# A change to a kernel

A Trainium2 kernel in Tile for eight cores. Each change is traced through the code before it is run; then its result is given, and at the end why.

## The inputs

From the reference program:

~~~python
kernel_name = 'mk_xattn_ffn_d1_seqx_r4_1bffce'
~~~

The reference program's inputs, by name, type and shape, before any split over the cores:

~~~text
x: bfloat16 [16, 128, 256]
ctx_1024: bfloat16 [16, 128, 256]
L0_xattn_Wq: bfloat16 [256, 256]
L0_xattn_bq: bfloat16 [256]
L0_xattn_Wk: bfloat16 [256, 256]
L0_xattn_bk: bfloat16 [256]
L0_xattn_Wv: bfloat16 [256, 256]
L0_xattn_bv: bfloat16 [256]
L0_xattn_Wo: bfloat16 [256, 256]
L0_xattn_bo: bfloat16 [256]
L0_ffn_wr: bfloat16 [256, 8]
L0_ffn_br: bfloat16 [8]
L0_ffn_w1: bfloat16 [8, 256, 1024]
L0_ffn_b1: bfloat16 [8, 1024]
L0_ffn_w2: bfloat16 [8, 1024, 256]
L0_ffn_b2: bfloat16 [8, 256]
~~~

## The kernel

This version passes the check below.

~~~python
import ml_dtypes
import numpy as np
from concourse import mybir
import concourse.bass as bass
AF = mybir.ActivationFunctionType
ALU = mybir.AluOpType
AX = mybir.AxisListType
BF = mybir.dt.bfloat16
F32 = mybir.dt.float32
I32 = mybir.dt.int32
U32 = mybir.dt.uint32
GROUPS = [list(range(8))]
CORES = ("core_a", "core_b", "hbm")
EPS = 1e-5
CAP = 128
NTOK = 512
WIDE = 1792 + CAP
def input_shard_spec():
    return {"x": (CORES, None, None), "ctx_1024": (CORES, None, None)}
def _consts():
    triu = np.triu(np.ones((128, 128), np.float32), 1)
    iota = np.tile(np.arange(256, dtype=np.float32), (128, 1))
    esel = np.zeros((128, 4, 128), np.float32)
    for g in range(4):
        for j in range(4):
            esel[32 * g + j, j, :] = 1.0
    return np.concatenate([triu, iota, esel.reshape(128, 512)], axis=1)
def kernel(tc, ins, outs):
    nc = tc.nc
    x, ctx = ins["x"], ins["ctx_1024"]
    w1, w2 = ins["L0_ffn_w1"], ins["L0_ffn_w2"]
    out = outs[0]
    ctab = nc.inline_tensor(_consts().astype(ml_dtypes.bfloat16), name="ctab")
    with tc.sbuf_pool(name="sb", bufs=1) as sb, tc.psum_pool(name="ps", bufs=1) as pp:
        def T(shape, dt, name):
            return sb.tile(shape, dt, name=name)
        def P(k, shape, dt, name):
            return pp.tile(shape, dt, name=name, tag=f"p{k}")
        xs = T([128, 2, 256], BF, "xs")
        cs = T([128, 2, 256], BF, "cs")
        cst = T([128, 896], BF, "cst")
        wt = {n: T([128, 2, 256], BF, "w" + n) for n in "qkvo"}
        ld = {n: ins["L0_xattn_W" + n][:, :].rearrange("(c p) i -> p c i", p=128) for n in "qkvo"}
        nc.sync.dma_start(out=xs[:], in_=x[:, :, :].rearrange("b p h -> p b h"))
        nc.sync.dma_start(out=wt["k"][:], in_=ld["k"])
        nc.sync.dma_start(out=cs[:], in_=ctx[:, :, :].rearrange("b p h -> p b h"))
        nc.sync.dma_start(out=wt["q"][:], in_=ld["q"])
        rows = T([8, 4, 32], BF, "rows")
        nc.vector.memset(rows[:], 0.0)
        nc.sync.dma_start(out=rows[0:4, :, 0:16], in_=ins["L0_xattn_bq"][:].rearrange("(j g d) -> j g d", g=4, d=16))
        nc.sync.dma_start(out=rows[4:8, :, 0:16], in_=ins["L0_xattn_bk"][:].rearrange("(j g d) -> j g d", g=4, d=16))
        nc.sync.dma_start(out=wt["v"][:], in_=ld["v"])
        nc.sync.dma_start(out=wt["o"][:], in_=ld["o"])
        brow = T([128, 2, 256], BF, "brow")
        brr = T([128, 8], BF, "brr")
        nc.vector.memset(brow[:], 0.0)
        nc.vector.memset(brr[:], 0.0)
        nc.sync.dma_start(out=brow[0:1, 0, :], in_=ins["L0_xattn_bv"][:].unsqueeze(0))
        nc.sync.dma_start(out=cst[:], in_=ctab[:, :])
        nc.sync.dma_start(out=brow[0:1, 1, :], in_=ins["L0_xattn_bo"][:].unsqueeze(0))
        nc.sync.dma_start(out=brr[0:1, :], in_=ins["L0_ffn_br"][:].unsqueeze(0))
        wr = T([128, 2, 8], BF, "wr")
        nc.sync.dma_start(out=wr[:], in_=ins["L0_ffn_wr"][:, :].rearrange("(c p) e -> p c e", p=128))
        spid = nc.sync.partition_id()
        b12 = T([10, 128], BF, "b12")
        w1s = T([128, 2, 1024], BF, "w1s")
        w2s = T([128, 8, 256], BF, "w2s")
        nc.sync.dma_start(out=w1s[:], in_=w1[bass.ds(spid, 1), :, :].rearrange("e (k p) f -> p (e k) f", p=128))
        nc.sync.dma_start(out=w2s[:], in_=w2[bass.ds(spid, 1), :, :].rearrange("e (k p) h -> p (e k) h", p=128))
        nc.sync.dma_start(out=b12[0:8, :], in_=ins["L0_ffn_b1"][bass.ds(spid, 1), :].rearrange("e (f p) -> (e f) p", p=128))
        nc.sync.dma_start(out=b12[8:10, :], in_=ins["L0_ffn_b2"][bass.ds(spid, 1), :].rearrange("e (f p) -> (e f) p", p=128))
        triu = cst[:, 0:128]
        iota = cst[:, 128:384]
        esel = cst[:, 384:896].rearrange("p (j k) -> p j k", j=4)
        ones = T([128, 256], BF, "ones")
        nc.vector.memset(ones[:], 1.0)
        ident = T([128, 128], BF, "ident")
        nc.gpsimd.affine_select(ident[:], ones[:, 0:128], pattern=[[1, 128]], compare_op=ALU.is_equal, fill=0.0, base=0, channel_multiplier=-1)
        mhalf = T([128, 2], F32, "mhalf")
        nc.gpsimd.memset(mhalf[:], -0.5)
        tiny = T([128, 1], F32, "tiny")
        nc.scalar.activation(tiny[:], ones[:, 0:1], AF.Exp)
        wtp = {}
        for n in "kq":
            wtp[n] = T([128, 2, 16, 32], BF, "wtp" + n)
            (nc.vector if n == "k" else nc.gpsimd).memset(wtp[n][:], 0.0)
        vp = T([128, 2, 16, 17], BF, "vp")
        mneg = T([128, 2, 128], BF, "mneg")
        wtt = {n: T([128, 2, 256], BF, "wtt" + n) for n in "vo"}
        def warm(k, n, name):
            ps = P(k, [128, 256], F32, name)
            for _ in range(n):
                nc.tensor.matmul(ps[:], ones[:, 0:128], ones[:], start=True, stop=True)
        warm(7, 14, "warm0")
        mva = T([128, 2, 2], F32, "mva")
        rsa = T([128, 2], F32, "rsa")
        for b in range(2):
            st = T([128, 6], F32, f"sta{b}")
            nc.vector.bn_stats(st[:], xs[:, b, :])
            nc.vector.bn_aggr(mva[:, b, :], st[:])
        nc.vector.tensor_scalar(rsa[:], mva[:, :, 1], EPS, None, op0=ALU.add)
        nc.gpsimd.tensor_tensor(rsa[:], rsa[:], mhalf[:], op=ALU.pow)
        nc.gpsimd.memset(mneg[:], 0.0)
        nc.gpsimd.memset(vp[:, :, :, 16:17], 1.0)
        xn = T([128, 2, 256], BF, "xn")
        def transp(src, k, name):
            ps = P(k, [128, 2, 256], BF, "tp" + name)
            for ic in range(2):
                for oc in range(2):
                    nc.tensor.transpose(ps[:, ic, oc * 128:(oc + 1) * 128], src[:, oc, ic * 128:(ic + 1) * 128], ident[:])
            return ps
        def padded(ps):
            return ps[:].rearrange("p c (h d) -> p (c h) d", d=16)
        xnT = T([128, 2, 256], BF, "xnT")
        ctT = T([128, 2, 256], BF, "ctT")
        qT = T([128, 4, 256], BF, "qT")
        kT = T([128, 4, 256], BF, "kT")
        ps = transp(wt["k"], 0, "k")
        nc.scalar.copy(wtp["k"][:].rearrange("p c h d -> p (c h) d")[:, :, 0:16], padded(ps))
        ps = transp(cs, 1, "c")
        nc.vector.tensor_copy(ctT[:], ps[:])
        ps = transp(wt["q"], 2, "q")
        nc.scalar.copy(wtp["q"][:].rearrange("p c h d -> p (c h) d")[:, :, 0:16], padded(ps))
        bps = P(7, [128, 8], BF, "bps")
        nc.tensor.transpose(bps[:], rows[:].rearrange("p g d -> p (g d)"), ident[0:8, 0:8])
        bqk = T([128, 8], F32, "bqk")
        nc.vector.tensor_copy(bqk[:], bps[:])
        bq4 = T([128, 4], F32, "bq4")
        nc.vector.tensor_scalar(bq4[:], bqk[:, 0:4], 0.25, None, op0=ALU.mult)
        for b in range(2):
            nc.vector.tensor_scalar(xn[:, b, :], xs[:, b, :], mva[:, b, 0:1], rsa[:, b:b + 1], op0=ALU.subtract, op1=ALU.mult)
        ps = transp(xn, 3, "x")
        nc.vector.tensor_copy(xnT[:], ps[:])
        def proj(n, act, banks):
            res = []
            for jj in range(2):
                ps = P(banks[jj], [128, 2, 256], F32, f"pr{n}{jj}")
                for j2 in range(2):
                    j = jj * 2 + j2
                    for ic in range(2):
                        nc.tensor.matmul(ps[:, j2, :], wtp[n][:, ic, 4 * j:4 * j + 4, :].rearrange("p h d -> p (h d)"), act[:, ic, :], start=(ic == 0), stop=(ic == 1))
                res.append(ps)
            return res
        pk = proj("k", ctT, (6, 7))
        for j in range(4):
            nc.scalar.activation(kT[:, j, :], pk[j // 2][:, j % 2, :], AF.Identity, bias=bqk[:, 4 + j:5 + j])
        pq = proj("q", xnT, (0, 1))
        for j in range(4):
            src = pq[j // 2][:, j % 2, :]
            if j % 2:
                nc.scalar.activation(qT[:, j, :], src, AF.Identity, bias=bq4[:, j:j + 1], scale=0.25)
            else:
                nc.vector.tensor_scalar(qT[:, j, :], src, bqk[:, j:j + 1], 0.25, op0=ALU.add, op1=ALU.mult)
        def scores(b):
            tb = slice(b * 128, (b + 1) * 128)
            for g in range(4):
                s = P(2 + g, [128, 4, 128], F32, f"S{b}{g}")
                r = slice(32 * g, 32 * g + 16)
                for j in range(4):
                    nc.tensor.matmul(s[:, j, :], qT[r, j, tb], kT[r, j, tb], start=True, stop=True)
                nc.vector.tensor_reduce(mneg[:, b, 32 * g:32 * g + 4], s[:], axis=AX.X, op=ALU.max, negate=True)
        pr = T([128, 2, 4, 4, 128], BF, "pr")
        def probs(b, banks, mb):
            tb = slice(b * 128, (b + 1) * 128)
            mtp = P(mb, [128, 128], BF, f"mtp{b}")
            nc.tensor.transpose(mtp[:], mneg[:, b, :], ident[:])
            mT = T([128, 128], BF, f"mT{b}")
            nc.vector.tensor_copy(mT[:], mtp[:])
            for g in range(4):
                s = P(banks[g], [128, 4, 128], F32, f"T{b}{g}")
                r = slice(32 * g, 32 * g + 16)
                r4 = slice(32 * g, 32 * g + 4)
                for j in range(4):
                    nc.tensor.matmul(s[:, j, :], kT[r, j, tb], qT[r, j, tb], start=True, stop=False)
                    nc.tensor.matmul(s[:, j, :], esel[r4, j, :], mT[r4, :], start=False, stop=True)
                nc.scalar.activation(pr[:, b, g, :, :], s[:], AF.Exp)
        scores(0)
        ps = transp(wt["v"], 6, "v")
        nc.scalar.copy(wtt["v"][:], ps[:])
        ps = transp(wt["o"], 7, "o")
        nc.scalar.copy(wtt["o"][:], ps[:])
        for b in range(2):
            ps = P(b, [128, 256], F32, f"V{b}")
            for ic in range(2):
                nc.tensor.matmul(ps[:], ctT[:, ic, b * 128:(b + 1) * 128], wtt["v"][:, ic, :], start=(ic == 0), stop=False)
            nc.tensor.matmul(ps[:], ones[:, 0:128], brow[:, 0, :], start=False, stop=True)
            nc.scalar.copy(vp[:, b, :, 0:16], ps[:].rearrange("p (h d) -> p h d", d=16))
        rps = P(6, [128, 2, 8], F32, "rps")
        for c in range(2):
            nc.tensor.matmul(rps[:, 0, :], ones[:, 0:128], wr[:, c, :], start=(c == 0), stop=(c == 1))
        nc.tensor.matmul(rps[:, 1, :], ones[:, 0:128], brr[:], start=True, stop=True)
        rcst = T([128, 2, 8], F32, "rcst")
        nc.scalar.copy(rcst[:], rps[:])
        probs(0, (0, 1, 7, 0), 6)
        scores(1)
        probs(1, (2, 3, 4, 5), 6)
        geluw = T([128, 1], F32, "geluw")
        nc.scalar.activation(geluw[:], tiny[:], AF.Gelu)
        x1 = T([128, 2, 256], F32, "x1")
        xn2 = T([128, 2, 256], BF, "xn2")
        oneh = T([128, 2, 8], BF, "oneh")
        lt = T([128, 2, 8], BF, "lt")
        for b in range(2):
            kav, kot, kat, kaT, ksc = ((1, 7, 0, 1, 7), (6, 2, 3, 4, 5))[b]
            av = P(kav, [128, 16, 17], F32, f"av{b}")
            for g in range(4):
                for j in range(4):
                    nc.tensor.matmul(av[:, 4 * j + g, :], pr[:, b, g, j, :], vp[:, b, 4 * j + g, :], start=True, stop=True)
            rc = T([128, 16], F32, f"rc{b}")
            nc.vector.reciprocal(rc[:], av[:, :, 16])
            ob = T([128, 16, 16], BF, f"ob{b}")
            nc.vector.tensor_tensor(ob[:], av[:, :, 0:16], rc[:].unsqueeze(2).broadcast_to([128, 16, 16]), op=ALU.mult)
            obf = ob[:].rearrange("p h d -> p (h d)")
            otp = P(kot, [128, 2, 128], BF, f"otp{b}")
            for c in range(2):
                nc.tensor.transpose(otp[:, c, :], obf[:, c * 128:(c + 1) * 128], ident[:])
            oT = T([128, 2, 128], BF, f"oT{b}")
            nc.vector.tensor_copy(oT[:], otp[:])
            at = P(kat, [128, 256], F32, f"at{b}")
            nc.tensor.matmul(at[:], ident[:], xs[:, b, :], start=True, stop=False)
            nc.tensor.matmul(at[:], ones[:, 0:128], brow[:, 1, :], start=False, stop=False)
            for c in range(2):
                nc.tensor.matmul(at[:], oT[:, c, :], wtt["o"][:, c, :], start=False, stop=(c == 1))
            aT = P(kaT, [128, 2, 128], F32, f"aT{b}")
            for h in range(2):
                hs = slice(h * 128, (h + 1) * 128)
                nc.tensor.matmul(aT[:, h, :], xs[:, b, hs], ident[:], start=True, stop=False)
                nc.tensor.matmul(aT[:, h, :], brow[:, 1, hs], ones[:, 0:128], start=False, stop=False)
                for c in range(2):
                    nc.tensor.matmul(aT[:, h, :], wtt["o"][:, c, hs], oT[:, c, :], start=False, stop=(c == 1))
            st = T([128, 6], F32, f"stb{b}")
            mv = T([128, 2], F32, f"mvb{b}")
            rs = T([128, 1], F32, f"rsb{b}")
            nm = T([128, 1], F32, f"nmb{b}")
            nc.vector.bn_stats(st[:], at[:])
            nc.vector.bn_aggr(mv[:], st[:])
            nc.vector.tensor_scalar(rs[:], mv[:, 1:2], EPS, None, op0=ALU.add)
            nc.gpsimd.tensor_tensor(rs[:], rs[:], mhalf[:, 0:1], op=ALU.pow)
            hi = T([128, 2, 128], BF, f"hi{b}")
            lo = T([128, 2, 128], BF, f"lo{b}")
            nc.scalar.copy(hi[:], aT[:])
            nc.vector.tensor_tensor(lo[:], aT[:], hi[:], op=ALU.subtract)
            sc = P(ksc, [128, 8], F32, f"sc{b}")
            for c in range(2):
                nc.tensor.matmul(sc[:], hi[:, c, :], wr[:, c, :], start=(c == 0), stop=False)
            for c in range(2):
                nc.tensor.matmul(sc[:], lo[:, c, :], wr[:, c, :], start=False, stop=(c == 1))
            nc.vector.tensor_scalar(nm[:], mv[:, 0:1], rs[:, 0:1], -1.0, op0=ALU.mult, op1=ALU.mult)
            nc.scalar.activation(xn2[:, b, :], at[:], AF.Identity, bias=nm[:, 0:1], scale=rs[:, 0:1])
            sb8 = T([128, 8], F32, f"sb8{b}")
            nc.vector.scalar_tensor_tensor(sb8[:], rcst[:, 0, :], nm[:, 0:1], rcst[:, 1, :], op0=ALU.mult, op1=ALU.add)
            s8 = T([128, 8], F32, f"s8{b}")
            nc.vector.scalar_tensor_tensor(s8[:], sc[:], rs[:, 0:1], sb8[:], op0=ALU.mult, op1=ALU.add)
            m8 = T([128, 8], F32, f"m8{b}")
            i8 = T([128, 8], U32, f"i8{b}")
            nc.vector.max(m8[:], s8[:])
            nc.vector.max_index(i8[:], m8[:], s8[:])
            nc.vector.tensor_scalar(lt[:, b, :], iota[:, 0:8], i8[:, 0:1], None, op0=ALU.is_gt)
            nc.vector.tensor_scalar(oneh[:, b, :], iota[:, 0:8], i8[:, 0:1], None, op0=ALU.is_equal)
            nc.scalar.copy(x1[:, b, :], at[:])
        stp = P(0, [128, 8], F32, "stp")
        for b in range(2):
            nc.tensor.matmul(stp[:], ones[:, 0:128], lt[:, b, :], start=(b == 0), stop=(b == 1))
        starts = T([128, 9], F32, "starts")
        nc.vector.memset(starts[:, 8:9], 256.0)
        nc.scalar.copy(starts[:, 0:8], stp[:])
        metas = T([128, 8, 9], F32, "metas")
        with tc.collective(replica_groups=GROUPS, shared_outs=[metas[:]], sems=1, stream="meta") as cc:
            inc = cc.remote_dma_broadcast_einops(metas[:], starts[:], remote_sem=cc.sems[0], repeat="R p f -> S p R f")
            cc.wait_inc(cc.sems[0], inc, acquire=[metas[:]])
        sel = T([128, 2, 256], BF, "sel")
        for b in range(2):
            cum = P((1, 7)[b], [128, 8], F32, f"cum{b}")
            nc.tensor.matmul(cum[:], triu, oneh[:, b, :], start=True, stop=False)
            if b:
                nc.tensor.matmul(cum[:], ones[:, 0:128], oneh[:, 0, :], start=False, stop=False)
            for b2 in range(2):
                nc.tensor.matmul(cum[:], ones[:, 0:128], lt[:, b2, :], start=False, stop=(b2 == 1))
            dj = T([128, 8], F32, f"dj{b}")
            ds = T([128, 1], F32, f"ds{b}")
            nc.vector.scalar_tensor_tensor(dj[:], cum[:], 1.0, oneh[:, b, :], op0=ALU.mult, op1=ALU.mult, accum_out=ds[:])
            nc.vector.tensor_scalar(sel[:, b, :], iota, ds[:, 0:1], None, op0=ALU.is_equal)
        xst = T([128, 2, 256], BF, "xst")
        for hc in range(2):
            xsp = P((6, 2)[hc], [128, 256], F32, f"xsp{hc}")
            for b in range(2):
                nc.tensor.matmul(xsp[:], xn2[:, b, hc * 128:(hc + 1) * 128], sel[:, b, :], start=(b == 0), stop=(b == 1))
            if hc:
                nc.scalar.copy(xst[:, hc, :], xsp[:])
            else:
                nc.vector.tensor_copy(xst[:, hc, :], xsp[:])
        recv = T([128, 8 * 512 + 128], BF, "recv")
        nc.gpsimd.memset(recv[:, 8 * 512:], 0.0)
        rv = recv[:, 0:4096].rearrange("p (r f) -> p r f", r=8)
        with tc.collective(replica_groups=GROUPS, shared_outs=[rv], sems=1, stream="disp") as cc:
            inc = cc.remote_dma_broadcast_einops(rv, xst[:].rearrange("p a b -> p (a b)"), remote_sem=cc.sems[0], repeat="R p f -> S p R f")
            cc.wait_inc(cc.sems[0], inc, acquire=[rv])
        xc = T([128, 2, WIDE], BF, "xc")
        nc.gpsimd.memset(xc[:, :, 0:NTOK], 0.0)
        yT = T([128, 2, WIDE], BF, "yT")
        nc.gpsimd.memset(yT[:, :, NTOK:], 0.0)
        pid = nc.vector.partition_id()
        nr = T([1, 8, 8], F32, "nr")
        nc.vector.tensor_tensor(nr[:], metas[0:1, :, 1:9], metas[0:1, :, 0:8], op=ALU.subtract)
        mine = T([1, 8], F32, "mine")
        nc.vector.tensor_copy(mine[:], nr[:].rearrange("p r e -> p e r")[:, bass.ds(pid, 1), :].rearrange("p e r -> p (e r)"))
        zero8 = T([1, 8], F32, "zero8")
        nc.vector.memset(zero8[:], 0.0)
        incl = T([1, 8], F32, "incl")
        nc.vector.tensor_tensor_scan(incl[:], mine[:], zero8[:], 0.0, op0=ALU.add, op1=ALU.add)
        regs = T([1, 24], I32, "regs")
        nc.vector.tensor_tensor(regs[:, 0:8], incl[:], mine[:], op=ALU.subtract)
        nc.vector.tensor_copy(regs[:, 8:16], metas[0:1, :, :].rearrange("p r e -> p e r")[:, bass.ds(pid, 1), :].rearrange("p e r -> p (e r)"))
        nc.vector.tensor_copy(regs[:, 16:24], starts[0:1, 0:8])
        why = "counts of at most 256 tokens per core by construction"
        _, offs = nc.values_load_multi_w_load_instructions(regs[0:1, 0:8], engines=[mybir.EngineType.DVE], min_val=0, max_val=1792, skip_runtime_bounds_check_because=why)
        _, srcs = nc.values_load_multi_w_load_instructions(regs[0:1, 8:24], engines=[mybir.EngineType.DVE], min_val=0, max_val=256, skip_runtime_bounds_check_because=why)
        selp = P(3, [128, 2, 256], BF, "selp")
        for jc in range(2):
            for b in range(2):
                nc.tensor.transpose(selp[:, jc, b * 128:(b + 1) * 128], sel[:, b, jc * 128:(jc + 1) * 128], ident[:])
        selT = T([128, 2, 256], BF, "selT")
        nc.scalar.copy(selT[:], selp[:])
        bp = P(0, [128, 10], BF, "bp")
        nc.tensor.transpose(bp[:], b12[:], ident[0:10, 0:10])
        bft = T([128, 10], F32, "bft")
        nc.scalar.copy(bft[:], bp[:])
        for r in range(8):
            nc.vector.tensor_copy(
                xc[:, :, bass.ds(offs[r], CAP)],
                bass.AP(recv[:].tensor, recv[:].offset, recv[:].ap)[:, bass.ds(srcs[r] + r * 512, 256 + CAP)].rearrange("p (a c) -> p a c", c=CAP)[:, 0:3:2, :],
            )
        gT = T([128, 8, NTOK], BF, "gT")
        yps = [P(4 + m, [128, NTOK], F32, f"y{m}") for m in range(2)]
        warm(7, 20, "warm1")
        hps = {}
        def up(f):
            hps[f] = P(f % 4, [128, NTOK], F32, f"h{f}")
            for k in range(2):
                nc.tensor.matmul(hps[f][:], w1s[:, k, f * 128:(f + 1) * 128], xc[:, k, 0:NTOK], start=(k == 0), stop=(k == 1))
            nc.scalar.activation(gT[:, f, :], hps[f][:], AF.Gelu, bias=bft[:, f:f + 1])
        up(0)
        up(1)
        for f in range(8):
            if f + 2 < 8:
                up(f + 2)
            for m in range(2):
                nc.tensor.matmul(yps[m][:], w2s[:, f, m * 128:(m + 1) * 128], gT[:, f, :], start=(f == 0), stop=(f == 7))
        nc.vector.tensor_scalar(yT[:, 0, 0:NTOK], yps[0][:], bft[:, 8:9], None, op0=ALU.add)
        nc.scalar.activation(yT[:, 1, 0:NTOK], yps[1][:], AF.Identity, bias=bft[:, 9:10])
        ret = T([128, 8, 2, CAP], BF, "ret")
        for r in range(8):
            nc.vector.tensor_copy(ret[:, r, :, :], yT[:, :, bass.ds(offs[r], CAP)])
        back = T([128, 8, 2 * CAP], BF, "back")
        with tc.collective(replica_groups=GROUPS, shared_outs=[back[:]], sems=1, stream="back") as cc:
            inc = cc.remote_dma_broadcast_einops(back[:], ret[:].rearrange("p r a c -> p r (a c)"), remote_sem=cc.sems[0], rearrange="R p S f -> S p R f")
            cc.wait_inc(cc.sems[0], inc, acquire=[back[:]])
        ys = T([128, 2, 256 + CAP], BF, "ys")
        for e in range(8):
            nc.vector.tensor_copy(ys[:, :, bass.ds(srcs[8 + e], CAP)], back[:, e, :].rearrange("p (a c) -> p a c", a=2))
        yr = T([128, 2, 256], BF, "yr")
        for jc in range(2):
            yrp = P((6, 0)[jc], [128, 256], BF, f"yrp{jc}")
            for hc in range(2):
                nc.tensor.transpose(yrp[:, hc * 128:(hc + 1) * 128], ys[:, hc, jc * 128:(jc + 1) * 128], ident[:])
            (nc.vector.tensor_copy if jc else nc.scalar.copy)(yr[:, jc, :], yrp[:])
        fin = T([128, 2, 256], BF, "fin")
        for b in range(2):
            fp = P((7, 1)[b], [128, 256], F32, f"fp{b}")
            for jc in range(2):
                nc.tensor.matmul(fp[:], selT[:, jc, b * 128:(b + 1) * 128], yr[:, jc, :], start=(jc == 0), stop=(jc == 1))
            nc.vector.tensor_tensor(fin[:, b, :], fp[:], x1[:, b, :], op=ALU.add)
        full = T([128, 8, 512], BF, "full")
        with tc.collective(replica_groups=GROUPS, shared_outs=[full[:]], sems=1, stream="fin") as cc:
            inc = cc.remote_dma_broadcast_einops(full[:], fin[:].rearrange("p a b -> p (a b)"), remote_sem=cc.sems[0], repeat="R p f -> S p R f")
            cc.wait_inc(cc.sems[0], inc, acquire=[full[:]])
        nc.sync.dma_start(out=out[:, :, :].rearrange("(r b) p h -> p r b h", b=2), in_=full[:].rearrange("p r (b h) -> p r b h", b=2))
~~~

## The check

Each version is built for the chip and then run in the instruction-level simulator with its race detector on. The run must end, and the outputs must be finite and agree with the reference within bounds. A version can fail by a data race, a semaphore race, a deadlock, NaN or inf, wrong values, a read of memory that it has not written, or a refusal by the build. The simulator fills memory that was never written with NaN and refuses most reads of bytes that still belong to an earlier tile. Tile gives a tile its slot at its first write; tiles of one tag take their slots in the order in which the code first writes them, while other ready work may be reordered; a deadlock over slots is found when the kernel is built. The race detector takes semaphore waits and drains, with what follows from them, as order. Queue order serves between TensorE's matmuls and transposes, except in the row-tile case below; on another engine it does not order a compute instruction's write after an earlier compute instruction's read, whatever the distance. It also counts as data races, when nothing orders them, two engines on one PSUM bank and 32-partition quadrant, reads included; two matmuls from different row tiles of one tiling mode into one bank and quadrant; and two Pool instructions in which different Q7 cores both read or both write the same 16 partitions, the cores being counted from each operand's start partition. A wait on an engine's compute instruction covers its earlier compute instructions. Most reads of SBUF or PSUM bytes last written under another tensor's name are refused, padding included.

## Change 1, to the kernel above

~~~diff
--- before.py
+++ after.py
@@ -2,6 +2,8 @@
 import numpy as np
 from concourse import mybir
 import concourse.bass as bass
+from concourse.libnrt import PhysicalAddress, get_dma_mask_from_physical
+from concourse.replica_groups import logical_to_physical_core_id
 AF = mybir.ActivationFunctionType
 ALU = mybir.AluOpType
 AX = mybir.AxisListType
@@ -15,6 +17,18 @@
 CAP = 128
 NTOK = 512
 WIDE = 1792 + CAP
+def route(arm):
+    me = arm.logical % 8
+    dst = home(arm)
+    return me, PhysicalAddress.from_phys(dst, node_id=arm.node_id_4), get_dma_mask_from_physical(int(arm) % 128, dst)
+def home(arm):
+    return logical_to_physical_core_id(arm.logical - arm.logical % 8, arm.node_id_4, trn_type="TRN2")
+def arrivals(arm):
+    base = arm.logical - arm.logical % 8
+    return sum(
+        bin(get_dma_mask_from_physical(logical_to_physical_core_id(base + r, arm.node_id_4, trn_type="TRN2"), home(arm))).count("1")
+        for r in range(8)
+    )
 def input_shard_spec():
     return {"x": (CORES, None, None), "ctx_1024": (CORES, None, None)}
 def _consts():
@@ -371,7 +385,16 @@
                 nc.tensor.matmul(fp[:], selT[:, jc, b * 128:(b + 1) * 128], yr[:, jc, :], start=(jc == 0), stop=(jc == 1))
             nc.vector.tensor_tensor(fin[:, b, :], fp[:], x1[:, b, :], op=ALU.add)
         full = T([128, 8, 512], BF, "full")
-        with tc.collective(replica_groups=GROUPS, shared_outs=[full[:]], sems=1, stream="fin") as cc:
-            inc = cc.remote_dma_broadcast_einops(full[:], fin[:].rearrange("p a b -> p (a b)"), remote_sem=cc.sems[0], repeat="R p f -> S p R f")
-            cc.wait_inc(cc.sems[0], inc, acquire=[full[:]])
-        nc.sync.dma_start(out=out[:, :, :].rearrange("(r b) p h -> p r b h", b=2), in_=full[:].rearrange("p r (b h) -> p r b h", b=2))
+        with tc.collective(replica_groups=GROUPS, shared_outs=[full[:]], sems=2, stream="fin") as cc:
+            for arm in tc.SwitchCoreId([mybir.EngineType.Pool]):
+                me, dst, mask = route(arm)
+                for b in range(2):
+                    cols = slice(b * 256, b * 256 + 256)
+                    cc.remote_dma(full[:, me, cols], fin[:, b, :], remote_sem=cc.sems[b], dma_engine_mask=mask, pid=dst.pnc, routing_id=dst.rid)
+                if me == 0:
+                    for b in range(2):
+                        cc.wait_inc(cc.sems[b], arrivals(arm), acquire=[full[:, :, b * 256:b * 256 + 256]])
+        ov = out[:, :, :].rearrange("(r b) p h -> p r b h", b=2)
+        fv = full[:].rearrange("p r (b h) -> p r b h", b=2)
+        for b in range(2):
+            nc.sync.dma_start(out=ov[:, :, b, :], in_=fv[:, :, b, :])
~~~

### Trace

1. The diff, hunk by hunk.
 - Imports: `PhysicalAddress`, `get_dma_mask_from_physical`, `logical_to_physical_core_id`.
 - Helpers: `route` gives a core's index `me`, a destination and an engine mask. `home` gives the physical id of the group's first logical core. `arrivals` sums mask bits over eight senders. No buffer is touched.
 - Tail: the "fin" collective goes from `sems=1` to `sems=2`. The broadcast into `full` becomes two `cc.remote_dma` calls per core, issued from Pool inside `tc.SwitchCoreId`. `cc.wait_inc` stands under `if me == 0`.
 - Store: one store of `out` becomes two, by `b`, from `fv[:, :, b, :]`. No PSUM bank, pool tag or SBUF tile is added.

2. Helpers, by number. For logical core 0, `me = 0` and `dst` is the physical id of logical 0. For core 3, `me = 3` and `arm.logical - arm.logical % 8 = 0`, the same destination. For core 7, `me = 7`, again logical 0. So all eight cores send to one core, and that core sends to itself.

3. Shapes of the sends. `full` is [128, 8, 512] BF. `full[:, me, cols]` with `cols = slice(0, 256)` or `slice(256, 512)` is [128, 256]; `fin[:, b, :]` is [128, 256] BF. Core 0 fills columns 0 to 511 of row 0, core 3 row 3, core 7 row 7. The eight rows times two halves tile `full` once on core 0, with no overlap. Partitions come from dim 0 on both sides.

4. Does the source exist before it is sent? `nc.vector.tensor_tensor(fin[:, b, :], fp[:], x1[:, b, :], op=ALU.add)` writes each half on VectorE, and the sends read that tile by name, so the dependency is tracked. `fin` is never written again, so a slow send has no later writer to collide with.

5. Semaphore arithmetic on core 0. Sender r raises `cc.sems[b]` with `mask` from `get_dma_mask_from_physical(int(arm) % 128, dst)`. The receiver waits for `arrivals(arm)`, the sum over r = 0..7 of the popcount of the mask from base + r to home. Could a wait for half 0 be met by half 1's increments? Half 0 uses `cc.sems[0]` and half 1 `cc.sems[1]`, so the streams never mix. The Trainium skill warns on the DMA page that two transfers sharing a semaphore can pass a partial wait with data still missing; here the threshold is the full total of all eight senders, so every part must have landed. That reading takes a mask bit to be one increment; how `cc.remote_dma` posts its increments is not printed.

6. Hang: does any core wait for something that never comes? Only `me == 0` waits for arrivals, and core 0 is the core everyone sends to, itself included. Cores 1 to 7 issue two sends and pass on. Core 0's sends stand before its waits in the arm, so its own contribution is issued first. No cycle shows in the printed lines.

7. The store on core 0. `cc.wait_inc(cc.sems[b], ..., acquire=[full[:, :, b * 256:b * 256 + 256]])` acquires each half, and `nc.sync.dma_start(out=ov[:, :, b, :], in_=fv[:, :, b, :])` reads the same half: `fv` splits 512 as (b h) with h = 256, so b = 1 is columns 256 to 511. `ov` is [p, r, b, h] with `b` selected, giving [128, 8, 256] on both sides. The Pool acquire orders the SP store after it. Core 0's output is complete and has the old values.

8. The removed block carried two things for every core: data arriving in its own `full`, through `repeat="R p f -> S p R f"`, and `cc.wait_inc(cc.sems[0], inc, acquire=[full[:]])` on every core. Who writes `full` on core 3 now? Its own sends name `full[:, me, cols]` as destination, but `pid=dst.pnc, routing_id=dst.rid` place that write in core 0's SBUF. No other core sends to core 3. No memset of `full` exists, and the only earlier use of the name is `T([128, 8, 512], BF, "full")`, which is allocation. So on cores 1 to 7 no byte of `full` is written.

9. Is the store guarded on those cores? `for b in range(2): nc.sync.dma_start(out=ov[:, :, b, :], in_=fv[:, :, b, :])` stands after the collective and outside the arms. It runs on every core. On core 3, b = 0 reads 8 rows of 256 columns on 128 partitions, all never written, and puts them into `out`; b = 1 does the same for the rest. By the check's text such bytes are NaN, so the whole of `out` on cores 1 to 7 becomes NaN.

10. Could those bytes be an earlier tile's instead? The `sb` pool has `bufs=1` and each `T(...)` call passes its own `name`, so `full` shares no slot with another tile in the printed lines. Unwritten fill, not stale data, is the case.

11. Does anything excuse the seven outputs? `input_shard_spec` names shards for `x` and `ctx_1024` only; no line says that `out` counts on core 0 alone, and the passing code filled `out` on each core. Which cores' outputs are compared is not printed. If only the first core's is taken, step 7 makes the result right.

12. Weighing. Steps 3 to 7 leave core 0 sound: its riskiest access, the SP read of `full`, is closed by the two acquires. Steps 8 and 9 leave cores 1 to 7 storing NaN into their `out` on every schedule. The unwritten read itself is a copy, and the text says such memory is filled with NaN, so the fault should show as non-finite output. The forecast is NaN in the outputs of the cores that receive nothing, with a real remainder for a check that reads only core 0.

Verdict before the run: it produces NaN or inf (chance of passing: 34 in 100).

### Result

The version read memory that it had not written, or went out of bounds.

~~~text
concourse.bass_interp.WorkerFailure: Worker process crashed during simulation: 2 (exit code 1), 3 (exit code 1), 4 (exit code 1), 5 (exit code 1), 6 (exit code 1), 7 (exit code 1), 8 (exit code 1)
Worker 2 raised RuntimeError: Attempt to read data for sbuf tensor full_804 (id: 100) accessed memory that's uninitialized
(The other workers' errors are in this exception's `raised`, and on stderr.)
~~~

## Trying a fix

Steps 8 and 9 found this fault. The message stops at the read of `full_804` instead of reporting NaN. Workers 2 to 8 are the seven cores with `me` 1 to 7, which receive nothing; worker 1, the home core, is absent. The unguarded stores set it off. A repair must confine them to the receiving core's arm.

~~~diff
--- before.py
+++ after.py
@@ -395,6 +395,6 @@
                     for b in range(2):
                         cc.wait_inc(cc.sems[b], arrivals(arm), acquire=[full[:, :, b * 256:b * 256 + 256]])
-        ov = out[:, :, :].rearrange("(r b) p h -> p r b h", b=2)
-        fv = full[:].rearrange("p r (b h) -> p r b h", b=2)
-        for b in range(2):
-            nc.sync.dma_start(out=ov[:, :, b, :], in_=fv[:, :, b, :])
+                    ov = out[:, :, :].rearrange("(r b) p h -> p r b h", b=2)
+                    fv = full[:].rearrange("p r (b h) -> p r b h", b=2)
+                    for b in range(2):
+                        nc.gpsimd.dma_start(out=ov[:, :, b, :], in_=fv[:, :, b, :])
~~~

Only the arm with `me == 0` now reads `full`, and each store waits for that arm's count on its half, so no core reads unwritten bytes. The stores move to Pool because the switch names only that engine. The new risks are a local DMA inside the collective's arm, and an `out` that seven cores never write: a check that compares every core would still fail. One that takes the first core's output should pass. Chance of passing: 72 in 100.

The patched version passed the check.

The pass confirms that no core reads an unwritten `full` any more and that the counts of `arrivals(arm)` hold; the patched version was not run on a chip. It cures the fault. It gives up the stores on SP, now on Pool, and any `out` on the other seven cores. "A repair must confine them" is too strong: a guard after the join would close the read too. That workers 2 to 8 are `me` 1 to 7 is likely, not printed.

## Why change 1 failed

The deciding rule stands in the check's text: a version can fail by a read of memory that it has not written, here one whose bytes are only copied to an output. What protected the store before the change was the push with `repeat="R p f -> S p R f"`, which filled `full` on every core. On a chip the failing version would likely store leftover bytes on the seven cores, in outputs that this check does not judge (not run).

The trace in hindsight. The trace found the cause but not the manner of failure. Steps 8 and 9 decided it. Step 9's "the whole of `out` on cores 1 to 7 becomes NaN" is false: the run stopped at the read, which is refused. Step 12's forecast of non-finite output falls with it. Step 11's "step 7 makes the result right" is false too: the crash comes before any comparison. Step 6's "Only `me == 0` waits" is loose: `cc.wait_inc` executes nothing there, and step 7's "Pool acquire" holds no engine; the store itself waits for the count. Step 5 left open whether a mask bit is one increment; the patched version's pass fits that reading. Step 11's doubt about which outputs count is settled: the patched version passes although seven cores store nothing into `out`.

To carry over. When a broadcast that filled a buffer on every core becomes sends to one core, check every later read of that buffer on the other cores: a store outside the per-core arms still runs there and reads bytes that nobody wrote.
